# A change to a kernel

A Trainium2 kernel in Tile for eight cores. Each change is traced through the code before it is run; then its result is given, and at the end why.

## The inputs

From the reference program:

~~~python
kernel_name = 'mk_conv_attn_hybrid_d2_conv_nchw512_r4_565495'
~~~

The reference program's inputs, by name, type and shape, before any split over the cores:

~~~text
x: bfloat16 [8, 128, 16, 16]
L0_conv_wq: bfloat16 [64, 128]
L0_conv_bq: bfloat16 [64]
L0_conv_wk: bfloat16 [64, 128]
L0_conv_bk: bfloat16 [64]
L0_conv_wv: bfloat16 [128, 128]
L0_conv_wkm: bfloat16 [1, 128]
L0_conv_bkm: bfloat16 [1]
L0_conv_gamma: bfloat16 [1]
L1_attn_q_w: bfloat16 [128, 128]
L1_attn_q_b: bfloat16 [128]
L1_attn_k_w: bfloat16 [128, 128]
L1_attn_k_b: bfloat16 [128]
L1_attn_v_w: bfloat16 [128, 128]
L1_attn_v_b: bfloat16 [128]
L1_attn_out_w: bfloat16 [128, 128]
L1_attn_out_b: bfloat16 [128]
L1_ffn_router_w: bfloat16 [128, 8]
L1_ffn_w1: bfloat16 [8, 128, 256]
L1_ffn_w2: bfloat16 [8, 256, 128]
L1_ffn_w3: bfloat16 [8, 128, 256]
~~~

## The kernel

This version passes the check below. Lines that stand in the diff are not repeated here, as marked.

~~~python
import math
from concourse import bass, mybir
from concourse.libnrt import (
    PhysicalAddress,
    get_dma_mask_from_physical,
    logical_to_physical_core_id,
)
BF = mybir.dt.bfloat16
F32 = mybir.dt.float32
ALU = mybir.AluOpType
ACT = mybir.ActivationFunctionType
AX = mybir.AxisListType
def input_shard_spec():
    return {}
def kernel(tc, ins, outs):
# ... lines 16 to 45 stand in the diff
            ab[n] = load(nc.gpsimd, f"{n}_b", [128, 1], ins[f"L1_attn_{n}_b"].rearrange("(p o) -> p o", o=1))
        ob = load(nc.gpsimd, "out_b", [1, 128], ins["L1_attn_out_b"].rearrange("(o p) -> o p", o=1))
        rw = load(nc.gpsimd, "rw", [128, 8], ins["L1_ffn_router_w"][:, :])
# ... lines 49 to 287 stand in the diff
~~~

## The check

Each version is built for the chip and then run in the instruction-level simulator with its race detector on. The run must end, and the outputs must be finite and agree with the reference within bounds. A version can fail by a data race, a semaphore race, a deadlock, NaN or inf, wrong values, a read of memory that it has not written, or a refusal by the build. The simulator fills memory that was never written with NaN and refuses most reads of bytes that still belong to an earlier tile. Tile gives a tile its slot at its first write; tiles of one tag take their slots in the order in which the code first writes them, while other ready work may be reordered; a deadlock over slots is found when the kernel is built.

## Change 1, to the kernel above

~~~diff
--- before.py
+++ after.py
@@ -16,30 +16,39 @@
     nc = tc.nc
     out = outs[0]
     x = ins["x"].rearrange("b c h w -> c b (h w)")
-    pid = nc.vector.partition_id()
     with (
         tc.tile_pool(name="const", bufs=1) as cp,
         tc.tile_pool(name="work", bufs=1) as wp,
-        tc.tile_pool(name="psum", bufs=8, space=bass.MemoryType.PSUM) as pp,
+        tc.tile_pool(name="psc", bufs=4, space=bass.MemoryType.PSUM) as pc,
+        tc.tile_pool(name="psm", bufs=3, space=bass.MemoryType.PSUM) as pm,
+        tc.tile_pool(name="psy", bufs=1, space=bass.MemoryType.PSUM) as py,
     ):
-        def bank(dt=F32):
-            n = 512 if dt == F32 else 1024
-            return pp.tile([128, n], dt, tag="ps", name="ps")
+        def cbank(dt=F32):
+            return pc.tile([128, 512 if dt == F32 else 1024], dt, tag="c", name="c")
+        def mbank():
+            return pm.tile([128, 512], F32, tag="m", name="m")
+        def wt(shape, dt, name):
+            return wp.tile(shape, dt, name=name)
         def load(eng, name, shape, src, dt=BF):
             t = cp.tile(shape, dt, name=name)
             eng.dma_start(out=t[:], in_=src)
             return t
+        pid = nc.vector.partition_id()
+        nc.scalar.preload_act_table_set("natural_log_exp_and_others")
+        xh = [cp.tile([128, 4, 256], BF, name=f"xh{i}") for i in range(2)]
         wq = load(nc.sync, "wq", [64, 128], ins["L0_conv_wq"][:, :])
-        xall = cp.tile([128, 8, 256], BF, name="xall")
-        nc.scalar.dma_start(out=xall[:, 0:4, :], in_=x[:, 0:4, :])
-        nc.sync.dma_start(out=xall[:, 4:8, :], in_=x[:, 4:8, :])
-        wk = load(nc.gpsimd, "wk", [64, 128], ins["L0_conv_wk"][:, :])
+        wk = load(nc.scalar, "wk", [64, 128], ins["L0_conv_wk"][:, :])
+        nc.gpsimd.dma_start(out=xh[0][:], in_=x[:, 0:4, :])
+        nc.sync.dma_start(out=xh[1][:], in_=x[:, 4:8, :])
+        bq = load(nc.scalar, "bq", [64, 1], ins["L0_conv_bq"].rearrange("(p o) -> p o", o=1))
+        wkm = load(nc.scalar, "wkm", [128, 1], ins["L0_conv_wkm"].rearrange("o c -> c o"))
         wv = load(nc.sync, "wv", [128, 128], ins["L0_conv_wv"][:, :])
-        bq = load(nc.gpsimd, "bq", [64, 1], ins["L0_conv_bq"].rearrange("(p o) -> p o", o=1))
-        wkm = load(nc.gpsimd, "wkm", [128, 1], ins["L0_conv_wkm"].rearrange("o c -> c o"))
-        gam = load(nc.gpsimd, "gam", [128, 1], ins["L0_conv_gamma"][:].partition_broadcast(128))
-        aw = {}
-        ab = {}
+        gam = load(nc.sync, "gam", [128, 1], ins["L0_conv_gamma"][:].partition_broadcast(128))
+        ident = cp.tile([128, 128], BF, name="ident")
+        nc.vector.memset(ident[:], 1.0)
+        nc.gpsimd.affine_select(out=ident[:], in_=ident[:], compare_op=ALU.is_equal, fill=0.0,
+                                base=0, pattern=[[-1, 128]], channel_multiplier=1)
+        aw, ab = {}, {}
         for n in ("q", "k", "v", "out"):
             aw[n] = load(nc.sync, f"{n}_w", [128, 128], ins[f"L1_attn_{n}_w"][:, :])
         for n in ("q", "k", "v"):
@@ -49,239 +58,307 @@
         w1 = load(nc.sync, "w1", [128, 8, 256], ins["L1_ffn_w1"].rearrange("e d f -> d e f"))
         w3 = load(nc.sync, "w3", [128, 8, 256], ins["L1_ffn_w3"].rearrange("e d f -> d e f"))
         w2 = load(nc.sync, "w2", [128, 8, 2, 128], ins["L1_ffn_w2"].rearrange("e (p j) d -> p e j d", j=2))
-        ident = cp.tile([128, 128], BF, name="ident")
-        nc.gpsimd.memset(ident[:], 1.0)
-        nc.gpsimd.affine_select(out=ident[:], in_=ident[:], compare_op=ALU.is_equal, fill=0.0,
-                                base=0, pattern=[[-1, 128]], channel_multiplier=1)
-        identh = cp.tile([128, 128], BF, name="identh")
-        nc.vector.tensor_scalar_mul(identh[:], ident[:], 0.5)
-        identf = cp.tile([128, 128], F32, name="identf")
-        nc.vector.tensor_copy(identf[:], ident[:])
-        blk = cp.tile([128, 128], BF, name="blk")
-        nc.gpsimd.memset(blk[:], 1.0)
-        nc.gpsimd.affine_select(out=blk[:].rearrange("p (h d) -> p h d", d=16), in_=blk[:].rearrange("p (h d) -> p h d", d=16),
-                                compare_op=ALU.is_ge, fill=0.0, base=0, pattern=[[-16, 8], [0, 16]], channel_multiplier=1)
-        nc.gpsimd.affine_select(out=blk[:].rearrange("p (h d) -> p h d", d=16), in_=blk[:].rearrange("p (h d) -> p h d", d=16),
-                                compare_op=ALU.is_ge, fill=0.0, base=15, pattern=[[16, 8], [0, 16]], channel_multiplier=-1)
-        wd = cp.tile([128, 8, 128], BF, name="wd")
-        for d in range(8):
-            nc.gpsimd.tensor_scalar(wd[:, d, :], blk[:], math.cos(math.pi / 16 * d), 1.0, ALU.mult, ALU.mult)
-        ones = cp.tile([1, 128], BF, name="ones")
-        nc.vector.memset(ones[:], 1.0)
-        eps5 = cp.tile([128, 1], F32, name="eps5")
-        nc.vector.memset(eps5[:], 1e-5)
-        every = cp.tile([128, 8, 256], BF, name="every")
-        nc.gpsimd.memset(every[:], 0.0)
-        mt_ps = bank()
-        nc.tensor.matmul(mt_ps[:, 0:128], lhsT=wq[:], rhs=wk[:], start=True, stop=True)
-        nc.tensor.matmul(mt_ps[:, 128:129], lhsT=wk[:], rhs=bq[:], start=True, stop=True)
-        mt = cp.tile([128, 128], BF, name="mt")
-        nc.vector.tensor_scalar_mul(mt[:], mt_ps[:, 0:128], 0.125)
-        u = cp.tile([128, 1], F32, name="u")
-        nc.vector.scalar_tensor_tensor(u[:], mt_ps[:, 128:129], 0.125, wkm[:], ALU.mult, ALU.add)
-        wt_ps = bank(BF)
-        gamf = cp.tile([128, 1], F32, name="gamf")
-        nc.vector.tensor_copy(gamf[:], gam[:])
-        nc.tensor.transpose(wt_ps[:, 0:128], wv[:], ident[:])
-        wvT = cp.tile([128, 128], BF, name="wvT")
-        nc.vector.tensor_scalar_mul(wvT[:], wt_ps[:, 0:128], gamf[:])
-        wt2_ps = bank(BF)
-        awT = cp.tile([128, 4, 128], BF, name="awT")
-        for i, n in enumerate(("q", "k", "v", "out")):
-            nc.tensor.transpose(wt2_ps[:, i * 128:(i + 1) * 128], aw[n][:], ident[:])
-        nc.scalar.copy(awT[:].rearrange("p a b -> p (a b)"), wt2_ps[:, 0:512])
-        abf = cp.tile([128, 3], F32, name="abf")
-        for i, n in enumerate(("q", "k", "v")):
-            nc.vector.tensor_copy(abf[:, i:i + 1], ab[n][:])
-        xown = wp.tile([128, 8, 32], BF, name="xown")
-        nc.vector.tensor_copy(xown[:, 0:4, :], xall[:, 0:4, bass.ds(pid * 32, 32)])
-        nc.vector.tensor_copy(xown[:, 4:8, :], xall[:, 4:8, bass.ds(pid * 32, 32)])
-        xo = xown[:].rearrange("p b m -> p (b m)")
-        g_ps = bank()
-        nc.tensor.matmul(g_ps[:, 0:256], lhsT=mt[:], rhs=xo, start=True, stop=True)
-        g = wp.tile([128, 256], BF, name="g")
-        nc.vector.tensor_scalar_add(g[:], g_ps[:, 0:256], u[:])
-        sim = bank()
-        for b in range(8):
-            g2, j = divmod(b, 4)
-            nc.tensor.matmul(sim[32 * j:32 * j + 32, g2 * 256:(g2 + 1) * 256],
-                             lhsT=g[:, b * 32:(b + 1) * 32], rhs=xall[:, b, :], start=True, stop=True)
-        nmax = wp.tile([128, 2], F32, name="nmax")
-        nc.vector.tensor_reduce(nmax[:], sim[:].rearrange("p (g n) -> p g n", g=2), axis=AX.X, op=ALU.max, negate=True)
-        P = wp.tile([128, 2, 256], BF, name="P")
-        ssum = wp.tile([128, 2], F32, name="ssum")
-        for g2 in range(2):
-            nc.scalar.activation(P[:, g2, :], sim[:, g2 * 256:(g2 + 1) * 256], ACT.Exp, bias=nmax[:, g2:g2 + 1],
-                                 accum_out=ssum[:, g2:g2 + 1])
-        rs = wp.tile([128, 2], F32, name="rs")
-        nc.vector.reciprocal(rs[:], ssum[:])
-        vT = wp.tile([128, 8, 2, 128], BF, name="vT")
-        for q4 in range(4):
-            v_ps = bank()
-            for i in range(4):
-                b, h = divmod(q4 * 4 + i, 2)
-                nc.tensor.matmul(v_ps[:, i * 128:(i + 1) * 128], lhsT=xall[:, b, h * 128:(h + 1) * 128],
-                                 rhs=wvT[:], start=True, stop=True)
-            dst = vT[:, 2 * q4:2 * q4 + 2, :, :].rearrange("p a h o -> p (a h o)")
-            if q4 % 2:
-                nc.vector.tensor_copy(dst, v_ps[:])
-            else:
-                nc.scalar.copy(dst, v_ps[:])
-        xT_ps = bank(BF)
-        for g2 in range(2):
-            nc.tensor.transpose(xT_ps[:, g2 * 128:(g2 + 1) * 128], xo[:, g2 * 128:(g2 + 1) * 128], ident[:])
-        xT = wp.tile([128, 2, 128], BF, name="xT")
-        nc.vector.tensor_copy(xT[:].rearrange("p a b -> p (a b)"), xT_ps[:, 0:256])
-        PT = wp.tile([128, 4, 128], BF, name="PT")
-        pt_ps = bank(BF)
-        for i in range(4):
-            g2, h = divmod(i, 2)
-            nc.tensor.transpose(pt_ps[:, i * 128:(i + 1) * 128], P[:, g2, h * 128:(h + 1) * 128], ident[:])
-        nc.vector.tensor_copy(PT[:, 0:2, :].rearrange("p a b -> p (a b)"), pt_ps[:, 0:256])
-        nc.vector.tensor_copy(PT[:, 2:4, :].rearrange("p a b -> p (a b)"), pt_ps[:, 256:512])
-        x1 = wp.tile([128, 2, 128], F32, name="x1")
-        for g2 in range(2):
-            av = bank()
-            for j in range(4):
-                b = 4 * g2 + j
-                for h in range(2):
-                    nc.tensor.matmul(av[32 * j:32 * j + 32, 0:128], lhsT=PT[:, 2 * g2 + h, 32 * j:32 * j + 32],
-                                     rhs=vT[:, b, h, :], start=(h == 0), stop=(h == 1))
-            nc.vector.scalar_tensor_tensor(x1[:, g2, :], av[:, 0:128], rs[:, g2:g2 + 1], xT[:, g2, :], ALU.mult, ALU.add)
-        def layernorm(src, tag):
-            st = wp.tile([128, 2, 6], F32, name=f"st{tag}")
-            mv = wp.tile([128, 2, 2], F32, name=f"mv{tag}")
-            for g2 in range(2):
-                nc.vector.bn_stats(st[:, g2, :], src[:, g2, :])
-                nc.vector.bn_aggr(mv[:, g2, :], st[:, g2, :])
-            ln = wp.tile([128, 2], F32, name=f"ln{tag}")
-            rstd = wp.tile([128, 2], F32, name=f"rstd{tag}")
-            nc.scalar.activation(ln[:], mv[:, :, 1], ACT.Ln, bias=eps5[:])
-            nc.scalar.activation(rstd[:], ln[:], ACT.Exp, scale=-0.5)
-            xn = wp.tile([128, 2, 128], BF, name=f"xn{tag}")
-            for g2 in range(2):
-                nc.vector.tensor_scalar(xn[:, g2, :], src[:, g2, :], mv[:, g2, 0:1], rstd[:, g2:g2 + 1],
-                                        ALU.subtract, ALU.mult)
-            t_ps = bank(BF)
-            for g2 in range(2):
-                nc.tensor.transpose(t_ps[:, g2 * 128:(g2 + 1) * 128], xn[:, g2, :], ident[:])
-            xnT = wp.tile([128, 256], BF, name=f"xnT{tag}")
-            nc.vector.tensor_copy(xnT[:], t_ps[:, 0:256])
-            return xnT
-        lnT = layernorm(x1, "a")
-        qkv = {}
-        for i, n in enumerate(("k", "q", "v")):
-            wi = ("q", "k", "v").index(n)
-            ps = bank()
-            nc.tensor.matmul(ps[:, 0:256], lhsT=awT[:, wi, :], rhs=lnT[:], start=True, stop=True)
-            t = wp.tile([128, 256], BF, name=f"t_{n}")
-            if n == "q":
-                nc.vector.tensor_scalar(t[:], ps[:, 0:256], abf[:, wi:wi + 1], 0.0, ALU.add, ALU.max)
-            elif n == "k":
-                nc.scalar.activation(t[:], ps[:, 0:256], ACT.Relu, bias=abf[:, wi:wi + 1])
-            else:
-                nc.scalar.activation(t[:], ps[:, 0:256], ACT.Identity, bias=abf[:, wi:wi + 1])
-            qkv[n] = t
-        offs = [0, 256, 512, 704, 864, 1024, 1120, 1184]
-        prod = wp.tile([128, 1280], BF, name="prod")
-        den = bank()
-        num = bank()
-        T = wp.tile([128, 1280], BF, name="T")
-        sb = [bank(), bank(), bank()]
-        for d in range(8):
-            L = 256 - 32 * d
-            o = offs[d]
-            nc.vector.tensor_tensor(prod[:, o:o + L], qkv["q"][:, 32 * d:], qkv["k"][:, 0:L], ALU.mult)
-        for d in range(8):
-            L = 256 - 32 * d
-            o = offs[d]
-            bk, so = divmod(o, 512)
-            nc.tensor.matmul(sb[bk][:, so:so + L], lhsT=wd[:, d, :], rhs=prod[:, o:o + L], start=True, stop=True)
-            nc.tensor.matmul(den[:, 32 * d:256], lhsT=wd[:, d, :], rhs=prod[:, o:o + L], start=(d == 0), stop=(d == 7))
-            nc.vector.tensor_tensor(T[:, o:o + L], sb[bk][:, so:so + L], qkv["v"][:, 0:L], ALU.mult)
-        for d in range(8):
-            L = 256 - 32 * d
-            o = offs[d]
-            nc.tensor.matmul(num[:, 32 * d:256], lhsT=ident[:], rhs=T[:, o:o + L], start=(d == 0), stop=(d == 7))
-        denc = wp.tile([128, 256], F32, name="denc")
-        nc.vector.tensor_scalar_max(denc[:], den[:, 0:256], 1e-6)
-        rden = wp.tile([128, 256], F32, name="rden")
-        nc.vector.reciprocal(rden[:], denc[:])
-        att = wp.tile([128, 256], BF, name="att")
-        nc.vector.tensor_tensor(att[:], num[:, 0:256], rden[:], ALU.mult)
-        ao = bank()
-        for g2 in range(2):
-            nc.tensor.matmul(ao[:, g2 * 128:(g2 + 1) * 128], lhsT=att[:, g2 * 128:(g2 + 1) * 128], rhs=awT[:, 3, :],
-                             start=True, stop=False)
-            nc.tensor.matmul(ao[:, g2 * 128:(g2 + 1) * 128], lhsT=ones[:], rhs=ob[:], start=False, stop=True)
-        x2 = wp.tile([128, 2, 128], F32, name="x2")
-        nc.vector.tensor_tensor(x2[:].rearrange("p a b -> p (a b)"), ao[:, 0:256], x1[:].rearrange("p a b -> p (a b)"), ALU.add)
-        x2T = layernorm(x2, "b")
-        lg = bank()
-        for g2 in range(2):
-            nc.tensor.matmul(lg[:, g2 * 8:(g2 + 1) * 8], lhsT=x2T[:, g2 * 128:(g2 + 1) * 128], rhs=rw[:], start=True, stop=True)
-        m8 = wp.tile([128, 2, 8], F32, name="m8")
-        nb = wp.tile([128, 2], F32, name="nb")
-        th = wp.tile([128, 2, 8], F32, name="th")
-        mk = wp.tile([128, 2, 8], F32, name="mk")
-        for g2 in range(2):
-            nc.vector.max(m8[:, g2, :], lg[:, g2 * 8:(g2 + 1) * 8])
-        nc.vector.tensor_scalar(nb[:], m8[:, :, 0], -0.5, None, ALU.mult)
-        nc.vector.scalar_tensor_tensor(nb[:], m8[:, :, 1], -0.5, nb[:], ALU.mult, ALU.add)
-        for g2 in range(2):
-            nc.scalar.activation(th[:, g2, :], lg[:, g2 * 8:(g2 + 1) * 8], ACT.Tanh, bias=nb[:, g2:g2 + 1])
-            nc.vector.tensor_scalar(mk[:, g2, :], lg[:, g2 * 8:(g2 + 1) * 8], m8[:, g2, 1:2], None, ALU.is_ge)
-        cmb = wp.tile([128, 2, 8], BF, name="cmb")
-        nc.vector.scalar_tensor_tensor(cmb[:].rearrange("p a b -> p (a b)"), th[:].rearrange("p a b -> p (a b)"), 1.0,
-                                       mk[:].rearrange("p a b -> p (a b)"), ALU.add, ALU.mult)
-        x2s = wp.tile([128, 8, 256], BF, name="x2s")
-        for ep in range(4):
-            cb = bank()
-            for i in range(2):
-                for g2 in range(2):
-                    e = ep * 2 + i
-                    nc.tensor.matmul(cb[:, i * 256 + g2 * 128:i * 256 + (g2 + 1) * 128],
-                                     lhsT=cmb[:, g2, e:e + 1].to_broadcast([128, 128]), rhs=identh[:], start=True, stop=True)
-            for i in range(2):
-                nc.vector.tensor_tensor(x2s[:, ep * 2 + i, :], cb[:, i * 256:(i + 1) * 256], x2T[:], ALU.mult)
-        y = bank()
-        sg = wp.tile([128, 8, 512], BF, name="sg")
-        h = wp.tile([128, 8, 2, 256], BF, name="h")
-        for e in range(8):
-            gp = bank()
-            for j in range(2):
-                nc.tensor.matmul(gp[:, j * 256:(j + 1) * 256], lhsT=w1[:, e, j::2], rhs=x2T[:], start=True, stop=True)
-            nc.scalar.activation(sg[:, e, :], gp[:], ACT.Silu)
-            up = bank()
-            for j in range(2):
-                nc.tensor.matmul(up[:, j * 256:(j + 1) * 256], lhsT=w3[:, e, j::2], rhs=x2s[:, e, :], start=True, stop=True)
-            nc.vector.tensor_tensor(h[:, e, :, :].rearrange("p a b -> p (a b)"), up[:], sg[:, e, :], ALU.mult)
-            for j in range(2):
-                nc.tensor.matmul(y[:, 0:256], lhsT=w2[:, e, j, :], rhs=h[:, e, j, :],
-                                 start=(e == 0 and j == 0), stop=(e == 7 and j == 1))
-            if e == 0:
-                for g2 in range(2):
-                    nc.tensor.matmul(y[:, g2 * 128:(g2 + 1) * 128], lhsT=x2[:, g2, :], rhs=identf[:], start=False, stop=False)
-        nc.vector.tensor_copy(every[:, 0, :], y[:, 0:256])
-        fin = wp.tile([128, 8, 256], BF, name="fin")
-        with tc.collective(replica_groups=[list(range(8))], shared_outs=[every[:]], sems=1) as cc:
-            (recv,) = cc.sems
-            for arm in tc.SwitchCoreId([mybir.EngineType.Pool]):
-                rank = arm.logical % 8
-                base = arm.logical - rank
-                def phys(r):
-                    return logical_to_physical_core_id(base + r, arm.node_id_4)
-                if rank == 0:
-                    cc.wait_entry_barrier(synchronizes=[every[:]])
-                    n = sum(bin(get_dma_mask_from_physical(phys(r), phys(0))).count("1") for r in range(1, 8))
-                    cc.wait_inc(recv, n, acquire=[every[:]])
+        every = [cp.tile([128, 8, 128], BF, name=f"every{i}") for i in range(2)]
+        for i in range(2):
+            nc.vector.memset(every[i][:], 0.0)
+        with tc.collective(replica_groups=[list(range(8))], shared_outs=[every[0][:], every[1][:]], sems=2) as cc:
+            blk = cp.tile([128, 128], BF, name="blk")
+            nc.vector.memset(blk[:], 1.0)
+            b3 = blk[:].rearrange("p (h d) -> p h d", d=16)
+            nc.gpsimd.affine_select(out=b3, in_=b3, compare_op=ALU.is_ge, fill=0.0, base=0,
+                                    pattern=[[-16, 8], [0, 16]], channel_multiplier=1)
+            nc.gpsimd.affine_select(out=b3, in_=b3, compare_op=ALU.is_ge, fill=0.0, base=15,
+                                    pattern=[[16, 8], [0, 16]], channel_multiplier=-1)
+            wd = cp.tile([128, 8, 128], BF, name="wd")
+            for d in range(8):
+                nc.gpsimd.tensor_scalar(wd[:, d, :], blk[:], math.cos(math.pi / 16 * d), 1.0, ALU.mult, ALU.mult)
+            identh = cp.tile([128, 128], BF, name="identh")
+            nc.gpsimd.tensor_scalar(identh[:], ident[:], 0.5, 1.0, ALU.mult, ALU.mult)
+            identf = cp.tile([128, 128], F32, name="identf")
+            nc.gpsimd.tensor_copy(identf[:], ident[:])
+            ones = cp.tile([1, 128], BF, name="ones")
+            nc.vector.memset(ones[:], 1.0)
+            eps5 = cp.tile([128, 1], F32, name="eps5")
+            nc.vector.memset(eps5[:], 1e-5)
+            mhalf = cp.tile([128, 1], F32, name="mhalf")
+            nc.vector.memset(mhalf[:], -0.5)
+            kpad = cp.tile([128, 352], BF, name="kpad")
+            vpad = cp.tile([128, 352], BF, name="vpad")
+            nc.vector.memset(kpad[:, 0:96], 0.0)
+            nc.vector.memset(vpad[:, 0:96], 0.0)
+            mt_ps = cbank()
+            nc.tensor.matmul(mt_ps[:, 0:128], lhsT=wq[:], rhs=wk[:], start=True, stop=True)
+            nc.tensor.matmul(mt_ps[:, 128:129], lhsT=wk[:], rhs=bq[:], start=True, stop=True)
+            mt = cp.tile([128, 128], BF, name="mt")
+            nc.vector.tensor_scalar_mul(mt[:], mt_ps[:, 0:128], 0.125)
+            u = cp.tile([128, 1], F32, name="u")
+            nc.vector.scalar_tensor_tensor(u[:], mt_ps[:, 128:129], 0.125, wkm[:], ALU.mult, ALU.add)
+            gamf = cp.tile([128, 1], F32, name="gamf")
+            nc.vector.tensor_copy(gamf[:], gam[:])
+            wvT = cp.tile([128, 128], BF, name="wvT")
+            awT = cp.tile([128, 4, 128], BF, name="awT")
+            abf = cp.tile([128, 3], F32, name="abf")
+            rwf = cp.tile([128, 8], F32, name="rwf")
+            def prep_wv():
+                ps = cbank(BF)
+                nc.tensor.transpose(ps[:, 0:128], wv[:], ident[:])
+                nc.vector.tensor_scalar_mul(wvT[:], ps[:, 0:128], gamf[:])
+            def prep_attn():
+                ps = cbank(BF)
+                for i, n in enumerate(("q", "k", "v", "out")):
+                    nc.tensor.transpose(ps[:, i * 128:(i + 1) * 128], aw[n][:], ident[:])
+                nc.scalar.copy(awT[:].rearrange("p a b -> p (a b)"), ps[:, 0:512])
+                for i, n in enumerate(("q", "k", "v")):
+                    nc.gpsimd.tensor_copy(abf[:, i:i + 1], ab[n][:])
+                nc.gpsimd.tensor_copy(rwf[:], rw[:])
+            def rstd_act(var, tag):
+                ln = wt([128, 1], F32, f"ln{tag}")
+                r = wt([128, 1], F32, f"rstd{tag}")
+                nc.scalar.activation(ln[:], var, ACT.Ln, bias=eps5[:])
+                nc.scalar.activation(r[:], ln[:], ACT.Exp, scale=-0.5)
+                return r
+            def rstd_pool(var, tag):
+                ve = wt([128, 1], F32, f"ve{tag}")
+                r = wt([128, 1], F32, f"rstd{tag}")
+                nc.vector.tensor_scalar_add(ve[:], var, 1e-5)
+                nc.gpsimd.tensor_tensor(r[:], ve[:], mhalf[:], ALU.pow)
+                return r
+            def stats(src, tag):
+                st = wt([128, 6], F32, f"st{tag}")
+                mv = wt([128, 2], F32, f"mv{tag}")
+                nc.vector.bn_stats(st[:], src)
+                nc.vector.bn_aggr(mv[:], st[:])
+                return mv
+            X1, X2, X2T, CMB = {}, {}, {}, {}
+            def l0(h):
+                xs = xh[h]
+                xo = wt([128, 4, 32], BF, f"xo{h}")
+                nc.vector.tensor_copy(xo[:], xs[:, :, bass.ds(pid * 32, 32)])
+                xof = xo[:].rearrange("p b m -> p (b m)")
+                g_ps = cbank()
+                nc.tensor.matmul(g_ps[:, 0:128], lhsT=mt[:], rhs=xof, start=True, stop=True)
+                g = wt([128, 128], BF, f"g{h}")
+                nc.vector.tensor_scalar_add(g[:], g_ps[:, 0:128], u[:])
+                sim = cbank()
+                for j in range(4):
+                    nc.tensor.matmul(sim[32 * j:32 * j + 32, 0:256], lhsT=g[:, j * 32:(j + 1) * 32], rhs=xs[:, j, :],
+                                     start=True, stop=True)
+                nmax = wt([128, 1], F32, f"nmax{h}")
+                nc.vector.tensor_reduce(nmax[:], sim[:, 0:256], axis=AX.X, op=ALU.max, negate=True)
+                P = wt([128, 256], BF, f"P{h}")
+                ssum = wt([128, 1], F32, f"ssum{h}")
+                nc.scalar.activation(P[:], sim[:, 0:256], ACT.Exp, bias=nmax[:], accum_out=ssum[:])
+                rs = wt([128, 1], F32, f"rs{h}")
+                nc.vector.reciprocal(rs[:], ssum[:])
+                if h == 0:
+                    prep_wv()
+                vT = wt([128, 4, 2, 128], BF, f"vT{h}")
+                for p in range(2):
+                    v_ps = cbank()
+                    for i in range(4):
+                        j, hh = divmod(p * 4 + i, 2)
+                        nc.tensor.matmul(v_ps[:, i * 128:(i + 1) * 128], lhsT=xs[:, j, hh * 128:(hh + 1) * 128],
+                                         rhs=wvT[:], start=True, stop=True)
+                    dst = vT[:, 2 * p:2 * p + 2, :, :].rearrange("p a h o -> p (a h o)")
+                    if p:
+                        nc.vector.tensor_copy(dst, v_ps[:])
+                    else:
+                        nc.scalar.copy(dst, v_ps[:])
+                xT_ps = cbank(BF)
+                nc.tensor.transpose(xT_ps[:, 0:128], xof, ident[:])
+                xT = wt([128, 128], BF, f"xT{h}")
+                nc.scalar.copy(xT[:], xT_ps[:, 0:128])
+                pt_ps = cbank(BF)
+                for i in range(2):
+                    nc.tensor.transpose(pt_ps[:, i * 128:(i + 1) * 128], P[:, i * 128:(i + 1) * 128], ident[:])
+                PT = wt([128, 2, 128], BF, f"PT{h}")
+                nc.vector.tensor_copy(PT[:].rearrange("p a b -> p (a b)"), pt_ps[:, 0:256])
+                av = cbank()
+                for j in range(4):
+                    for i in range(2):
+                        nc.tensor.matmul(av[32 * j:32 * j + 32, 0:128], lhsT=PT[:, i, 32 * j:32 * j + 32],
+                                         rhs=vT[:, j, i, :], start=(i == 0), stop=(i == 1))
+                x1 = wt([128, 128], F32, f"x1{h}")
+                nc.vector.scalar_tensor_tensor(x1[:], av[:, 0:128], rs[:], xT[:], ALU.mult, ALU.add)
+                X1[h] = x1
+            def attn(h):
+                x1 = X1[h]
+                mv = stats(x1[:], f"a{h}")
+                r = rstd_act(mv[:, 1:2], f"a{h}")
+                xn = wt([128, 128], BF, f"xn{h}")
+                nc.vector.tensor_scalar(xn[:], x1[:], mv[:, 0:1], r[:], ALU.subtract, ALU.mult)
+                t_ps = cbank(BF)
+                nc.tensor.transpose(t_ps[:, 0:128], xn[:], ident[:])
+                lT = wt([128, 128], BF, f"lT{h}")
+                nc.vector.tensor_copy(lT[:], t_ps[:, 0:128])
+                if h == 0:
+                    prep_attn()
+                o = 96 + 128 * h
+                q = wt([128, 128], BF, f"q{h}")
+                ps = cbank()
+                for i in range(3):
+                    nc.tensor.matmul(ps[:, i * 128:(i + 1) * 128], lhsT=awT[:, i, :], rhs=lT[:], start=True, stop=True)
+                nc.vector.tensor_scalar(q[:], ps[:, 0:128], abf[:, 0:1], 0.0, ALU.add, ALU.max)
+                nc.scalar.activation(kpad[:, o:o + 128], ps[:, 128:256], ACT.Relu, bias=abf[:, 1:2])
+                nc.scalar.activation(vpad[:, o:o + 128], ps[:, 256:384], ACT.Identity, bias=abf[:, 2:3])
+                nd = 4 if h == 0 else 8
+                def win(t, r0, n):
+                    a = t[:, 32 * r0:32 * r0 + 128]
+                    return bass.AP(a.tensor, a.offset, [a.ap[0], [32, n], [1, 128]])
+                prod = wt([128, nd, 128], BF, f"prod{h}")
+                T = wt([128, nd, 128], BF, f"T{h}")
+                qb = q[:].unsqueeze(1).to_broadcast([128, 4, 128])
+                for r0 in range(0, nd, 4):
+                    nc.vector.tensor_tensor(prod[:, r0:r0 + 4, :], qb, win(kpad, r0, 4), ALU.mult)
+                small = cbank()
+                for r in range(nd):
+                    d = nd - 1 - r
+                    nc.tensor.matmul(small[:, 0:8], lhsT=prod[:, r, :], rhs=wd[:, d, ::16], start=(r == 0), stop=(r == nd - 1))
+                rd = wt([128, 8], F32, f"rd{h}")
+                nc.vector.reciprocal(rd[:], small[:, 0:8])
+                rx = wt([128, 128], F32, f"rx{h}")
+                nc.vector.tensor_scalar_min(rx[:].rearrange("p (a b) -> p a b", b=16),
+                                            rd[:].unsqueeze(2).to_broadcast([128, 8, 16]), 1e6)
+                rb_ps = cbank()
+                nc.tensor.matmul(rb_ps[:, 0:128], lhsT=rx[:], rhs=identf[:],
+                                 start=True, stop=True)
+                rb = wt([128, 128], F32, f"rb{h}")
+                nc.scalar.copy(rb[:], rb_ps[:, 0:128])
+                for r0 in range(0, nd, 4):
+                    s_ps = cbank()
+                    for i in range(4):
+                        nc.tensor.matmul(s_ps[:, i * 128:(i + 1) * 128], lhsT=wd[:, nd - 1 - r0 - i, :], rhs=prod[:, r0 + i, :],
+                                         start=True, stop=True)
+                    nc.vector.tensor_tensor(T[:, r0:r0 + 4, :], s_ps[:].rearrange("p (a b) -> p a b", b=128), win(vpad, r0, 4),
+                                            ALU.mult)
+                num = cbank()
+                for r in range(nd):
+                    nc.tensor.matmul(num[:, 0:128], lhsT=ident[:], rhs=T[:, r, :], start=(r == 0), stop=(r == nd - 1))
+                att = wt([128, 128], BF, f"att{h}")
+                nc.vector.tensor_tensor(att[:], num[:, 0:128], rb[:], ALU.mult)
+                ao = cbank()
+                nc.tensor.matmul(ao[:, 0:128], lhsT=ones[:], rhs=ob[:], start=True, stop=False)
+                nc.tensor.matmul(ao[:, 0:128], lhsT=att[:], rhs=awT[:, 3, :], start=False, stop=True)
+                x2 = wt([128, 128], F32, f"x2{h}")
+                nc.vector.tensor_tensor(x2[:], ao[:, 0:128], x1[:], ALU.add)
+                X2[h] = x2
+            def router(h):
+                x2 = X2[h]
+                mv = stats(x2[:], f"b{h}")
+                r = rstd_act(mv[:, 1:2], f"b{h}") if h == 0 else rstd_pool(mv[:, 1:2], f"b{h}")
+                xn = wt([128, 128], F32, f"yn{h}")
+                nc.vector.tensor_scalar(xn[:], x2[:], mv[:, 0:1], r[:], ALU.subtract, ALU.mult)
+                t_ps = cbank()
+                nc.tensor.transpose(t_ps[:, 0:128], xn[:], identf[:])
+                x2T = wt([128, 128], BF, f"x2T{h}")
+                nc.vector.tensor_copy(x2T[:], t_ps[:, 0:128])
+                x2Tf = wt([128, 128], F32, f"x2Tf{h}")
+                nc.vector.tensor_copy(x2Tf[:], t_ps[:, 0:128])
+                X2T[h] = x2T
+                lg = cbank()
+                nc.tensor.matmul(lg[:, 0:8], lhsT=x2Tf[:], rhs=rwf[:], start=True, stop=True)
+                m8 = wt([128, 8], F32, f"m8{h}")
+                nc.vector.max(m8[:], lg[:, 0:8])
+                nb = wt([128, 1], F32, f"nb{h}")
+                nc.vector.tensor_scalar(nb[:], m8[:, 0:1], m8[:, 1:2], -0.5, ALU.add, ALU.mult)
+                th = wt([128, 8], F32, f"th{h}")
+                nc.scalar.activation(th[:], lg[:, 0:8], ACT.Tanh, bias=nb[:])
+                mk = wt([128, 8], F32, f"mk{h}")
+                nc.vector.tensor_scalar(mk[:], lg[:, 0:8], m8[:, 1:2], None, ALU.is_ge)
+                cmb = wt([128, 8], BF, f"cmb{h}")
+                nc.vector.scalar_tensor_tensor(cmb[:], th[:], 1.0, mk[:], ALU.add, ALU.mult)
+                CMB[h] = cmb
+            Y, XS, MINE = {}, {}, {}
+            def combine(h, half):
+                if half == 0:
+                    XS[h] = wt([128, 8, 128], BF, f"xs{h}")
+                cb = mbank()
+                for i in range(4):
+                    e = half * 4 + i
+                    nc.tensor.matmul(cb[:, i * 128:(i + 1) * 128], lhsT=CMB[h][:, e:e + 1].to_broadcast([128, 128]),
+                                     rhs=identh[:], start=True, stop=True)
+                x2b = X2T[h][:].unsqueeze(1).to_broadcast([128, 4, 128])
+                dst = XS[h][:, half * 4:half * 4 + 4, :]
+                if half == 0:
+                    nc.vector.tensor_tensor(dst, cb[:].rearrange("p (a b) -> p a b", b=128), x2b, ALU.mult)
                 else:
-                    pa = PhysicalAddress.from_phys(phys(0), node_id=arm.node_id_4)
-                    cc.remote_dma(every[:, rank, :], every[:, 0, :], remote_sem=recv, pid=pa.pnc, routing_id=pa.rid,
-                                  dma_engine_mask=get_dma_mask_from_physical(arm.pa.phys, pa.phys))
-        ev = every[:].rearrange("p r (b m) -> p b r m", b=8)
-        nc.vector.tensor_copy(fin[:, 0:4, :].rearrange("p b (r m) -> p b r m", r=8), ev[:, 0:4])
-        nc.vector.tensor_copy(fin[:, 4:8, :].rearrange("p b (r m) -> p b r m", r=8), ev[:, 4:8])
-        o = out.rearrange("b c h w -> c b (h w)")
-        nc.sync.dma_start(out=o[:, 0:4, :], in_=fin[:, 0:4, :])
-        nc.scalar.dma_start(out=o[:, 4:8, :], in_=fin[:, 4:8, :])
+                    cs = wt([128, 4, 128], BF, f"cs{h}")
+                    nc.scalar.copy(cs[:].rearrange("p a b -> p (a b)"), cb[:])
+                    nc.gpsimd.tensor_tensor(dst, cs[:], x2b, ALU.mult)
+            def moe_pair(h, p):
+                if p == 0:
+                    Y[h] = py.tile([128, 512], F32, tag="y", name="y")
+                y = Y[h]
+                gp = mbank()
+                for i in range(2):
+                    for j in range(2):
+                        nc.tensor.matmul(gp[:, (2 * i + j) * 128:(2 * i + j + 1) * 128], lhsT=w1[:, 2 * p + i, j::2],
+                                         rhs=X2T[h][:], start=True, stop=True)
+                sg = wt([128, 512], BF, f"sg{h}{p}")
+                nc.scalar.activation(sg[:], gp[:], ACT.Silu)
+                if p in (0, 1):
+                    combine(h, p)
+                up = mbank()
+                for i in range(2):
+                    for j in range(2):
+                        nc.tensor.matmul(up[:, (2 * i + j) * 128:(2 * i + j + 1) * 128], lhsT=w3[:, 2 * p + i, j::2],
+                                         rhs=XS[h][:, 2 * p + i, :], start=True, stop=True)
+                hb = wt([128, 512], BF, f"hb{h}{p}")
+                nc.vector.tensor_tensor(hb[:], up[:], sg[:], ALU.mult)
+                if p == 0:
+                    nc.tensor.matmul(y[:, 0:128], lhsT=X2[h][:], rhs=identf[:], start=True, stop=False)
+                for i in range(2):
+                    for j in range(2):
+                        nc.tensor.matmul(y[:, 0:128], lhsT=w2[:, 2 * p + i, j, :],
+                                         rhs=hb[:, (2 * i + j) * 128:(2 * i + j + 1) * 128],
+                                         start=False, stop=(p == 3 and i == 1 and j == 1))
+            def finish(h):
+                MINE[h] = wt([128, 128], BF, f"mine{h}")
+                nc.vector.tensor_copy(MINE[h][:], Y[h][:, 0:128])
+            def gather(h):
+                recv = cc.sems[h]
+                for arm in tc.SwitchCoreId([mybir.EngineType.Pool]):
+                    rank = arm.logical % 8
+                    base = arm.logical - rank
+                    def phys(r):
+                        return logical_to_physical_core_id(base + r, arm.node_id_4)
+                    if rank == 0:
+                        cc.wait_entry_barrier(synchronizes=[every[h][:]])
+                        n = sum(bin(get_dma_mask_from_physical(phys(r), phys(0))).count("1") for r in range(1, 8))
+                        cc.wait_inc(recv, n, acquire=[every[h][:]])
+                    else:
+                        pa = PhysicalAddress.from_phys(phys(0), node_id=arm.node_id_4)
+                        cc.remote_dma(every[h][:, rank, :], MINE[h][:], remote_sem=recv, pid=pa.pnc, routing_id=pa.rid,
+                                      dma_engine_mask=get_dma_mask_from_physical(arm.pa.phys, pa.phys))
+            od = out.rearrange("b c h w -> c b (h w)")
+            def store(h, engs):
+                fin = wt([128, 4, 256], BF, f"fin{h}")
+                f4 = fin[:].rearrange("p b (r m) -> p b r m", r=8)
+                nc.gpsimd.tensor_copy(f4[:, :, 0, :], MINE[h][:].rearrange("p (b m) -> p b m", b=4))
+                ev = every[h][:].rearrange("p r (b m) -> p b r m", b=4)
+                n = len(engs)
+                for i, (ce, de) in enumerate(engs):
+                    sl = slice(i * 4 // n, (i + 1) * 4 // n)
+                    for b in range(sl.start, sl.stop):
+                        cpf = ce.copy if ce is nc.scalar else ce.tensor_copy
+                        cpf(f4[:, b, 1:8, :], ev[:, b, 1:8, :])
+                    de.dma_start(out=od[:, 4 * h + sl.start:4 * h + sl.stop, :], in_=fin[:, sl, :])
+            l0(0)
+            attn(0)
+            router(0)
+            nc.scalar.preload_act_table_set("silu_and_others")
+            l0(1)
+            attn(1)
+            router(1)
+            for p in range(4):
+                moe_pair(0, p)
+            finish(0)
+            moe_pair(1, 0)
+            moe_pair(1, 1)
+            gather(0)
+            store(0, [(nc.gpsimd, nc.sync)])
+            moe_pair(1, 2)
+            moe_pair(1, 3)
+            finish(1)
+            gather(1)
+            store(1, [(nc.vector, nc.sync), (nc.scalar, nc.scalar)])
~~~

### Trace

1. Hunks in order.
   - Pools: one 8-bank `psum` becomes `psc` (4, tag c), `psm` (3, tag m), `psy` (1, tag y).
   - Loads: `xall` becomes `xh[0]` and `xh[1]`, each [128,4,256]; several loads change queue; two `preload_act_table_set` calls appear.
   - Collective: `every` becomes two [128,8,128] tiles; the collective opens before the compute with `sems=2`.
   - Constants: `mhalf`, `kpad` and `vpad` [128,352], `rwf`; `identh` and `identf` move to Pool.
   - Compute: `l0`, `attn`, `router`, `moe_pair`, `finish`, `gather`, `store` run per half of four batches (128 tokens).

2. PSUM slots. 4+3+1 is 8 tiles of 2 KiB, exactly the eight banks. Can a slot cycle form? In `attn(1)` the c order is `t_ps`, `ps`, `small`, `rb_ps`, `s_ps`, `s_ps`, `num`, `ao`. Each is drained by readers that need only earlier tiles: `small` by `reciprocal`, `rb_ps` by `scalar.copy`, each `s_ps` by its multiply into `T`. `num` is written after both `T` halves, and by then no earlier tile needs it. In m the order is `gp`, `cb`, `up`; `up` needs `XS`, which needs `cb`, which is earlier. For y, `Y[1]` is first written in `moe_pair(1,0)`, after `finish(0)` has read `Y[0]` in code order. No reader of an old tile waits for a newer one of its tag.

3. Names with `bufs=1`. The old `load` helper already gives each const its own slot by `name`. Do two new names collide? `x10`, `x20`, `xT0`, `x2T0`, `x2Tf0`, `xn0`, `yn0`, `xs0`, `xo0`, `lna0`, `lnb0`, `rstdb1`, `sg00` to `sg13` are all distinct, as are `every0` and `every1`. Closed.

4. L0, half 0. `xo` takes `xs[:, :, bass.ds(pid * 32, 32)]`, [128,4,32], on Vector, whose register `pid` is. `sim[32 * j:32 * j + 32, 0:256]` puts j=0..3 in four quadrants, each with its own start. The Trainium skill's PSUM page makes a start clear the bank only on the quadrants written, so j=3 does not clear j=0. `v_ps`: p=1, i=3 gives index 7, so j=3, hh=1, matching `vT[:, 2:4]`. `av` accumulates i=0,1 in one quadrant before the next j. `wvT` is written by `prep_wv()` before the first `v_ps`.

5. Attention windows. The old code pairs query column t with key t-32d. For h=0, `o` = 96, nd=4, and window r starts at 32r, so the own column 96+t lies 96-32r away: d=3-r, which `wd[:, nd - 1 - r0 - i, :]` uses. For h=1, `o` = 224 and d=7-r: r=0 gives d=7, r=3 gives d=4, r=7 gives d=0. The last window is columns 224 to 351, inside 352. Columns 0:96 are zeroed by memset, 96:224 by half 0's activations, 224:352 by half 1's. Half 0 reads only up to 96+127=223. All read bytes are written.

6. Projection order: `awT` and `abf` are both filled q,k,v, and `ps` slices 0, 128, 256 are q, k, v. `prep_attn()` runs before that read.

7. Denominator. `small[:, 0:8]` is tokens by heads, from `wd[:, d, ::16]`, one column per head. The old code did `tensor_scalar_max(…, 1e-6)` before `reciprocal`; the new one does `reciprocal(rd[:], small[:, 0:8])` and then `tensor_scalar_min(…, 1e6)`. Can `small` be exactly 0? q and k are rectified, so a first-batch token with no channel of a head positive in both gives 0, and with 16 channels that can happen. Then `rd` holds inf for one instruction. Sign: the terms are nonnegative and the cosine weights for d≤7 positive, so the result is +inf and min gives 1e6, which equals 1/1e-6. `rx` is finite before the identity matmul, so no inf times 0 occurs. The check printed asks for finite outputs; whether a transient inf alone is refused is not settled by the printed lines. This stays an open risk.

8. `rb_ps` = `rx`.T times identity puts tokens back on columns, matching `num` [channels, tokens]; `ao` starts with the bias matmul and ends with `att`. Correct.

9. Router. The transpose is fp32 in, fp32 PSUM, fp32 `identf`. `nb` = (m1+m2)·(-0.5), the same as before. For h=1, `gpsimd.tensor_tensor(r[:], ve[:], mhalf[:], ALU.pow)` reads SBUF only: `ve` from Vector, `mhalf` from memset. Variance plus 1e-5 is positive, so no NaN. The Trainium skill does not say whether Pool accepts pow here.

10. Experts. `combine(h, 0)` fills experts 0-3 before `up` of p=0 reads 0,1; `combine(h, 1)` fills 4-7 before p=2 reads them, while p=1 reads 2,3. Pool reads `cs`, an SBUF copy, not `cb`, so the rule that GpSimd cannot touch PSUM is kept. In y the start matmul is the residual, then 16 adds, the last with stop at p=3, i=1, j=1. No other group shares that bank.

11. Activation tables. The silu preload precedes `l0(1)`, which runs Exp, and `attn(1)`, which runs Ln. Is the wrong table read? The Trainium skill's ScalarE page says a back-end pass places a load before every activation that needs one, so the cost is extra loads rather than wrong values.

12. Gather. Senders no longer use `every[:, 0, :]`; `MINE[h]` is written by `finish(h)` before `gather(h)`. Each half has its own `cc.sems[h]`, and rank 0 waits for the summed mask bits of that half's seven DMAs, so increments of half 1 cannot meet half 0's wait. Rank 0 writes both `every` tiles by memset before the collective opens, so peers' data is not overwritten. Does calling `wait_entry_barrier` twice hang? Each call names its own tile in `synchronizes`; the body of that method is not printed, so nothing shows a count that is consumed. Rank 0's Pool stalls in `gather(0)`, but peers need nothing that Pool does later, so no cross-core cycle appears.

13. Store. `f4[:, :, 0, :]` takes own tokens, `f4[:, b, 1:8, :]` takes [128,7,32] from ranks 1-7, and ranges 0:4, or 0:2 and 2:4, cover `fin`. On rank 0 the read of `every[h]` follows `acquire=[every[h][:]]`. Other ranks read memset zeros, finite as before.

14. Weighing. Shapes, windows, slots and semaphores close. The remaining risks are the transient inf of step 7, the Pool pow of step 9 and the second entry-barrier wait of step 12; none is shown to fail by a printed line. The riskiest new access is the overlapping window read of `kpad` and `vpad`, closed by `o = 96 + 128 * h` and the memsets of 0:96. The forecast is a pass, with inf on the way as the leading alternative.

Verdict before the run: it passes the check (chance of passing: 66 in 100).

### Result

The version produced NaN or inf.

~~~text
concourse.bass_interp.WorkerFailure: Worker process crashed during simulation: 1 (exit code 1), 2 (exit code 1), 3 (exit code 1), 4 (exit code 1), 5 (exit code 1), 6 (exit code 1), 7 (exit code 1), 8 (exit code 1)
Worker 1 raised bass_rust.NonfiniteError: rd0_296 has 16 nonfinite elements, 0.09765625%
(The other workers' errors are in this exception's `raised`, and on stderr.)
~~~

## Trying a fix

Step 7 found this fault: `rd0_296` is the tile `rd0`, and its 16 nonfinite elements are reciprocals of zeros in `small[:, 0:8]`. All eight workers stop there. The floor must come before `reciprocal`; the later `tensor_scalar_min` is too late. The line serves both halves.

~~~diff
--- before.py
+++ after.py
@@ -216,5 +216,7 @@
                     nc.tensor.matmul(small[:, 0:8], lhsT=prod[:, r, :], rhs=wd[:, d, ::16], start=(r == 0), stop=(r == nd - 1))
                 rd = wt([128, 8], F32, f"rd{h}")
-                nc.vector.reciprocal(rd[:], small[:, 0:8])
+                dc = wt([128, 8], F32, f"dc{h}")
+                nc.vector.tensor_scalar_max(dc[:], small[:, 0:8], 1e-6)
+                nc.vector.reciprocal(rd[:], dc[:])
                 rx = wt([128, 128], F32, f"rx{h}")
                 nc.vector.tensor_scalar_min(rx[:].rearrange("p (a b) -> p a b", b=16),
~~~

With the floor at 1e-6 every reciprocal is finite and at most about 1e6, as in the old kernel, and the remaining min only spreads it over 16 channels. `dc0` and `dc1` are new names and take little SBUF; no PSUM tile is added. The other reciprocal, of `ssum`, is near 1 or above. What the early stop may have hidden is the Pool pow of half 1 and the second entry-barrier wait. Chance of passing: 72 in 100.

The patched version passed the check.

The pass confirms that the floor before `reciprocal` cures the fault for the check, and that step 9's Pool pow and step 12's second wait pass there; nothing ran on a chip. The patch gives up no part of the change. "All eight workers stop there" goes too far: all crashed, but only worker 1's error is printed. "16 nonfinite elements" need not be 16 zeros: `rd` holds 1024 elements, and the percentage fits 16 of 16384, likely one zero repeated by the broadcast. The sentence on `ssum` is true of `ssum` itself, which is near 1 or above; its reciprocal is near 1 or below.

## Why change 1 failed

The rule that decides the case comes from the message: here a nonfinite intermediate ends the run when the next instruction reads it, even if that instruction would bound it. Before the change `tensor_scalar_max(denc[:], den[:, 0:256], 1e-6)` kept every divisor positive, so no inf arose. By the code's arithmetic min(+inf, 1e6) is 1e6, equal to 1/1e-6, so the clamp would keep `rx` finite; what the chip gives for such a divisor was not run.

On a chip. Only the checker objects to this; by the code and the pages no harm to the result on a chip follows (not run).

The trace in hindsight. Step 7 left one point open: "whether a transient inf alone is refused is not settled by the printed lines". The check's own list of failures pointed to the answer: it names "NaN or inf" without limiting it to the outputs. Step 14 then forecast a pass while naming the inf as leading alternative. The reversed order of floor and reciprocal was the sign to follow. In half 0 a first-batch token has three of its four windows in the zeroed pad, so a zero sum is easy to reach there.

Step 11 leaned on the back-end pass for tables, which is sound for values. Step 12 treated the count wait as stalling Pool: "Rank 0's Pool stalls in `gather(0)`". `cc.wait_inc` by default holds no engine; later accesses to `every[h]` wait. The finding there is unchanged. The Pool `pow` of step 9 stands in the patched version too.

To carry over. When a change moves a clamp from before a reciprocal to after it, check whether the divisor can be exactly zero: this check refuses a nonfinite intermediate that the clamp reads, even if the clamp would make it finite.
